# Keys pass: the whole transposed activations are written by the scalar engine from the transpose bank instead of being re-added by the Pool engine

A Trainium2 kernel in raw Bass, reviewed for correctness before it was run.

## The reference

~~~python
import numpy as np
import jax
import jax.numpy as jnp
def _softmax(x, axis=-1):
    return jax.nn.softmax(x, axis=axis)
def _gelu(x):
    return jax.nn.gelu(x, approximate=True)
def _silu(x):
    return jax.nn.silu(x)
def _sigmoid(x):
    return jax.nn.sigmoid(x)
def _layernorm(x, axis=-1, eps=1e-05):
    m = jnp.mean(x, axis=axis, keepdims=True)
    v = jnp.var(x, axis=axis, keepdims=True)
    return (x - m) / jnp.sqrt(v + eps)
def _scatter_add(tgt, idx, src, axis=0):
    return tgt.at[idx].add(src)
def _segment_sum(src, seg, n):
    return jax.ops.segment_sum(src, seg, n)
kernel_name = 'mk_prb_d1_jaxref_r2_1632b0'
def setup_inputs(seed: int=0):
    np.random.seed(seed)
    _w = jnp.asarray
    def _L0_attn_setup():
        import jax, jax.numpy as jnp
        import numpy as np
        B, S, D = (4, 2048, 512)
        H = 16
        K = D // H
        M = 128
        FF = 2048
        EPS = 1e-06
        def _layernorm(x, g, b):
            mu = jnp.mean(x, axis=-1, keepdims=True)
            var = jnp.mean(jnp.square(x - mu), axis=-1, keepdims=True)
            return (x - mu) * jax.lax.rsqrt(var + EPS) * g + b
        def _phi(u, omega):
            proj = jnp.einsum('bhsk,mk->bhsm', u, omega)
            sq = 0.5 * jnp.sum(u * u, axis=-1, keepdims=True)
            stab = jnp.max(proj, axis=-1, keepdims=True)
            m = jnp.asarray(M, u.dtype)
            return jnp.exp(proj - sq - stab) / jnp.sqrt(m) + 1e-06
        def _performer_attn(x, wq, wk, wv, wo, omega):
            q = jnp.einsum('bsd,dhk->bhsk', x, wq)
            k = jnp.einsum('bsd,dhk->bhsk', x, wk)
            v = jnp.einsum('bsd,dhk->bhsk', x, wv)
            scale = jnp.asarray(K, x.dtype) ** (-0.25)
            pq = _phi(q * scale, omega)
            pk = _phi(k * scale, omega)
            kv = jnp.einsum('bhsm,bhsk->bhmk', pk, v)
            z = jnp.sum(pk, axis=2)
            num = jnp.einsum('bhsm,bhmk->bhsk', pq, kv)
            den = jnp.einsum('bhsm,bhm->bhs', pq, z)
            out = num / den[..., None]
            out = out.transpose(0, 2, 1, 3).reshape(x.shape[0], x.shape[1], H * K)
            return out @ wo
        key = jax.random.key(seed)
        ks = jax.random.split(key, 12)
        s_in = 1.0 / np.sqrt(D)
        s_ff = 1.0 / np.sqrt(FF)
        return {'x': jax.random.normal(ks[0], (B, S, D), jnp.float32), 'wq': jax.random.normal(ks[1], (D, H, K), jnp.float32) * s_in, 'wk': jax.random.normal(ks[2], (D, H, K), jnp.float32) * s_in, 'wv': jax.random.normal(ks[3], (D, H, K), jnp.float32) * s_in, 'wo': jax.random.normal(ks[4], (H * K, D), jnp.float32) * s_in, 'omega': jax.random.normal(ks[5], (M, K), jnp.float32), 'ln1_g': jnp.ones((D,), jnp.float32), 'ln1_b': jnp.zeros((D,), jnp.float32), 'w1': jax.random.normal(ks[6], (D, FF), jnp.float32) * s_in, 'b1': jnp.zeros((FF,), jnp.float32), 'w2': jax.random.normal(ks[7], (FF, D), jnp.float32) * s_ff, 'b2': jnp.zeros((D,), jnp.float32), 'ln2_g': jnp.ones((D,), jnp.float32), 'ln2_b': jnp.zeros((D,), jnp.float32)}
    _L0_attn_in = _L0_attn_setup()
    def _L0_ffn_setup():
        import jax, jax.numpy as jnp
        import numpy as np
        DIM = 512
        def _reference_tuple_inner(x, W_r, W_k, W_v, mu_r, mu_k):
            B, T, C = x.shape
            x_prev = jnp.concatenate([jnp.zeros((B, 1, C), x.dtype), x[:, :-1, :]], axis=1)
            xr = mu_r * x + (1.0 - mu_r) * x_prev
            xk = mu_k * x + (1.0 - mu_k) * x_prev
            r = jax.nn.sigmoid(jnp.einsum('btc,dc->btd', xr, W_r))
            k = jnp.einsum('btc,dc->btd', xk, W_k)
            k_act = jnp.square(jax.nn.relu(k))
            out = r * jnp.einsum('btc,dc->btd', k_act, W_v)
            new_state = x[:, -1, :]
            return (out, new_state)
        key = jax.random.key(seed)
        ks = jax.random.split(key, 6)
        B, T, C = (8, 1024, DIM)
        x = jax.random.normal(ks[0], (B, T, C), dtype=jnp.float32)
        s = 1.0 / np.sqrt(C)
        W_r = jax.random.uniform(ks[1], (C, C), jnp.float32, -s, s)
        W_k = jax.random.uniform(ks[2], (C, C), jnp.float32, -s, s)
        W_v = jax.random.uniform(ks[3], (C, C), jnp.float32, -s, s)
        mu_r = jax.random.uniform(ks[4], (C,), jnp.float32)
        mu_k = jax.random.uniform(ks[5], (C,), jnp.float32)
        return {'x': x, 'W_r': W_r, 'W_k': W_k, 'W_v': W_v, 'mu_r': mu_r, 'mu_k': mu_k}
    _L0_ffn_in = _L0_ffn_setup()
    _d = {'L0_attn_x': _L0_attn_in['x'], 'L0_attn_wq': _L0_attn_in['wq'], 'L0_attn_wk': _L0_attn_in['wk'], 'L0_attn_wv': _L0_attn_in['wv'], 'L0_attn_wo': _L0_attn_in['wo'], 'L0_attn_omega': _L0_attn_in['omega'], 'L0_attn_ln1_g': _L0_attn_in['ln1_g'], 'L0_attn_ln1_b': _L0_attn_in['ln1_b'], 'L0_attn_w1': _L0_attn_in['w1'], 'L0_attn_b1': _L0_attn_in['b1'], 'L0_attn_w2': _L0_attn_in['w2'], 'L0_attn_b2': _L0_attn_in['b2'], 'L0_attn_ln2_g': _L0_attn_in['ln2_g'], 'L0_attn_ln2_b': _L0_attn_in['ln2_b'], 'L0_ffn_W_r': _L0_ffn_in['W_r'], 'L0_ffn_W_k': _L0_ffn_in['W_k'], 'L0_ffn_W_v': _L0_ffn_in['W_v'], 'L0_ffn_mu_r': _L0_ffn_in['mu_r'], 'L0_ffn_mu_k': _L0_ffn_in['mu_k']}
    _x0 = _d['L0_attn_x']
    _d['L0_attn_x'] = jax.random.normal(jax.random.fold_in(jax.random.key(seed), 1), (8, 1024, 512), dtype=_x0.dtype)
    del _x0
    return _d
def reference(L0_attn_x, L0_attn_wq, L0_attn_wk, L0_attn_wv, L0_attn_wo, L0_attn_omega, L0_attn_ln1_g, L0_attn_ln1_b, L0_attn_w1, L0_attn_b1, L0_attn_w2, L0_attn_b2, L0_attn_ln2_g, L0_attn_ln2_b, L0_ffn_W_r, L0_ffn_W_k, L0_ffn_W_v, L0_ffn_mu_r, L0_ffn_mu_k):
    def _L0_attn_ref(x, wq, wk, wv, wo, omega, ln1_g, ln1_b, w1, b1, w2, b2, ln2_g, ln2_b):
        import jax, jax.numpy as jnp
        import numpy as np
        B, S, D = (4, 2048, 512)
        H = 16
        K = D // H
        M = 128
        FF = 2048
        EPS = 1e-06
        def _layernorm(x, g, b):
            mu = jnp.mean(x, axis=-1, keepdims=True)
            var = jnp.mean(jnp.square(x - mu), axis=-1, keepdims=True)
            return (x - mu) * jax.lax.rsqrt(var + EPS) * g + b
        def _phi(u, omega):
            proj = jnp.einsum('bhsk,mk->bhsm', u, omega)
            sq = 0.5 * jnp.sum(u * u, axis=-1, keepdims=True)
            stab = jnp.max(proj, axis=-1, keepdims=True)
            m = jnp.asarray(M, u.dtype)
            return jnp.exp(proj - sq - stab) / jnp.sqrt(m) + 1e-06
        def _performer_attn(x, wq, wk, wv, wo, omega):
            q = jnp.einsum('bsd,dhk->bhsk', x, wq)
            k = jnp.einsum('bsd,dhk->bhsk', x, wk)
            v = jnp.einsum('bsd,dhk->bhsk', x, wv)
            scale = jnp.asarray(K, x.dtype) ** (-0.25)
            pq = _phi(q * scale, omega)
            pk = _phi(k * scale, omega)
            kv = jnp.einsum('bhsm,bhsk->bhmk', pk, v)
            z = jnp.sum(pk, axis=2)
            num = jnp.einsum('bhsm,bhmk->bhsk', pq, kv)
            den = jnp.einsum('bhsm,bhm->bhs', pq, z)
            out = num / den[..., None]
            out = out.transpose(0, 2, 1, 3).reshape(x.shape[0], x.shape[1], H * K)
            return out @ wo
        h = _performer_attn(x, wq, wk, wv, wo, omega)
        x = _layernorm(x + h, ln1_g, ln1_b)
        h2 = jax.nn.gelu(x @ w1 + b1, approximate=False) @ w2 + b2
        x = _layernorm(x + h2, ln2_g, ln2_b)
        return x
    def _L0_ffn_ref(x, W_r, W_k, W_v, mu_r, mu_k):
        import jax, jax.numpy as jnp
        import numpy as np
        DIM = 512
        def _reference_tuple_inner(x, W_r, W_k, W_v, mu_r, mu_k):
            B, T, C = x.shape
            x_prev = jnp.concatenate([jnp.zeros((B, 1, C), x.dtype), x[:, :-1, :]], axis=1)
            xr = mu_r * x + (1.0 - mu_r) * x_prev
            xk = mu_k * x + (1.0 - mu_k) * x_prev
            r = jax.nn.sigmoid(jnp.einsum('btc,dc->btd', xr, W_r))
            k = jnp.einsum('btc,dc->btd', xk, W_k)
            k_act = jnp.square(jax.nn.relu(k))
            out = r * jnp.einsum('btc,dc->btd', k_act, W_v)
            new_state = x[:, -1, :]
            return (out, new_state)
        return _reference_tuple_inner(x, W_r, W_k, W_v, mu_r, mu_k)[0]
    x = L0_attn_x
    xn = _layernorm(x, axis=-1)
    x = x + _L0_attn_ref(xn, L0_attn_wq, L0_attn_wk, L0_attn_wv, L0_attn_wo, L0_attn_omega, L0_attn_ln1_g, L0_attn_ln1_b, L0_attn_w1, L0_attn_b1, L0_attn_w2, L0_attn_b2, L0_attn_ln2_g, L0_attn_ln2_b) + _L0_ffn_ref(xn, L0_ffn_W_r, L0_ffn_W_k, L0_ffn_W_v, L0_ffn_mu_r, L0_ffn_mu_k)
    return x
_drawn_inputs = setup_inputs
def setup_inputs(seed=0):
    import zlib
    import numpy as np
    out = dict(_drawn_inputs(seed))
    spreads = {'L0_attn_ln1_g': (1.0, 0.2),
     'L0_attn_ln1_b': (0.0, 0.1),
     'L0_attn_b1': (0.0, 0.271),
     'L0_attn_b2': (0.0, 0.1),
     'L0_attn_ln2_g': (1.0, 0.2),
     'L0_attn_ln2_b': (0.0, 0.1)}
    factors = {'L0_ffn_W_r': 6.077, 'L0_ffn_mu_r': 8.0}
    for name, (base, spread) in spreads.items():
        noise = np.random.default_rng([zlib.crc32(name.encode()), seed]).standard_normal(out[name].shape)
        drawn = base * np.exp(spread * noise) if base else spread * noise
        out[name] = jnp.asarray(drawn.astype(out[name].dtype))
    for name, factor in factors.items():
        out[name] = (out[name] * factor).astype(out[name].dtype)
    return out
~~~

## The kernel before

This version passed the check below.

Parts that the change does not touch are left out, as marked.

~~~python
import concourse.bass as bass
from concourse import mybir
from contextlib import ExitStack
FP32 = mybir.dt.float32
FP32R = mybir.dt.float32r
ALU = mybir.AluOpType
ACT = mybir.ActivationFunctionType
AX = mybir.AxisListType
P = 128
D = 512
H = 16
KD = D // H
M = 128
FF = 2048
NC = D // P
HC = P // KD
FC = FF // P
TG = 2
GT = TG * P
W = D
USCALE = float(KD) ** -0.25
FLOOR = 1e-6 * float(M) ** 0.5
EPS0, EPS1 = 1e-5, 1e-6
TERMS = ((0, 0), (0, 1), (1, 0))
class Scope:
    def __init__(self, nc, name):
        self.nc, self.name, self.sems = nc, name, []
    def sbuf_tensor(self, name, shape, dt):
        return self.nc.sbuf_tensor(self.name + name, shape, dt)
    def psum_tensor(self, name, shape, dt):
        return self.nc.psum_tensor(self.name + name, shape, dt)
    def sem(self, name):
        self.sems.append(self.nc.alloc_semaphore(self.name + name))
# ... lines 34 to 38 left out
class Bank:
    def __init__(self, mem, ctx, name):
        self.t = ctx.enter_context(mem.psum_tensor(name, [P, W], FP32))
        self.full = mem.sem(name + "_full")
        self.free = mem.sem(name + "_free")
class Pair:
    def __init__(self, mem, ctx, name, shape):
        self.hi = ctx.enter_context(mem.sbuf_tensor(name + "_hi", shape, FP32R))
        self.lo = ctx.enter_context(mem.sbuf_tensor(name + "_lo", shape, FP32R))
# ... lines 48 to 58 left out
def product(pe, out, stationary, moving, start, stop):
# ... lines 60 to 62 left out
    return last
def halves(bank):
    return bank.t[:, :].rearrange("p (a n) -> p a n", a=2)
def by_head(bank):
# ... lines 67 to 76 left out
def split_weights(mem, ctx, name, weights, stages, banks=(), ident=None):
# ... lines 78 to 111 left out
    def hi(act, part=every):
        for n, src, dst, fill, _ in steps:
# ... lines 114 to 117 left out
            else:
                act.wait_ge(turned_full, fill + 1)
            act.activation(dst[0], src, ACT.Copy).then_inc(rounded, 1)
    def lo(dve, part=every):
        for k, (n, src, dst, _, _) in enumerate(steps):
            if n not in part:
# ... lines 124 to 127 left out
class Norm:
    def __init__(self, mem, ctx, name, eps):
        def sb(n, shape):
            return ctx.enter_context(mem.sbuf_tensor(f"{name}_{n}", shape, FP32))
# ... lines 132 to 145 left out
    def reduce(self, dve, g, tiles):
# ... lines 147 to 152 left out
        dve.wait_ge(c, g * n + 4)
        dve.tensor_scalar(self.base[:, :], self.mv[:, :, 1], self.eps, None, ALU.add).then_inc(c, 1)
        dve.tensor_scalar(self.negmean[:, :], self.mv[:, :, 0], -1.0, None, ALU.mult).then_inc(c, 1)
    def invert(self, pool, g):
# ... lines 157 to 163 left out
def keys_pass(nc, x, wq, wk, wv, omega, xn_d, xT_d, u_d, kv_d, z_d, n_batches, groups_per_batch):
    G = n_batches * groups_per_batch
    GB = groups_per_batch
# ... lines 167 to 169 left out
    with ctx:
        def sb(name, shape, dt=FP32):
            return ctx.enter_context(mem.sbuf_tensor(name, shape, dt))
# ... lines 173 to 215 left out
        flat = [e[t][:, :, :].rearrange("p c (a n) -> p (c a) n", a=1) for t in range(TG)]
        stages = [flat[n // 2][:, n % 2 * TG:n % 2 * TG + TG, :] for n in range(2 * TG)]
        stages += [pk_in for pk_in in (z_sum[:, 0:TG, :], z_sum[:, TG:NC, :])]
        halves_of = []
        for n, src in (("k", wk), ("q", wq), ("v", wv)):
            view = src.rearrange("(c p) h k -> p c (h k)", p=P)
            for c in range(0, NC, TG):
                halves_of.append((view[:, c:c + TG, :], w[n][:, c:c + TG, :], False))
        load_w, _, hi_w, lo_w, w_split, _ = split_weights(mem, ctx, "w1", halves_of, stages)
        n_w = len(halves_of)
        def matrix(n):
            return range(n * n_w // 3, (n + 1) * n_w // 3)
        def rows(j):
            return slice(j * KD, (j + 1) * KD)
        PE_BODY = [("proj", 0, 0), ("k", 0, 1), ("k", 1, 1), ("q", 0, 1), ("proj", 1, 0), ("turn_k", 0, 1),
                   ("q", 1, 1), ("v", 0, 1), ("turn_k", 1, 1), ("kv", 0, 0), ("v", 1, 1), ("kv", 1, 0), ("kv", 2, 0),
                   ("turn_x", 0, 2), ("kv", 3, 0), ("turn_x", 1, 2)]
        DVE_BODY = [("top", 0, 0), ("sq", 0, 1), ("pk", 0, 0), ("top", 1, 0), ("pk", 1, 0), ("turn_k", 0, 1),
                    ("pk", 2, 0), ("pk", 3, 0), ("pk", 4, 0), ("stats", 0, 2), ("pk", 5, 0), ("kv", 0, 0),
                    ("turn_k", 1, 1), ("pk", 6, 0), ("kv", 1, 0), ("pk", 7, 0), ("sq", 1, 1), ("kv", 2, 0),
                    ("turn_x", 0, 2), ("v_out", 0, 1), ("kv", 3, 0), ("turn_x", 1, 2), ("v_out", 1, 1)]
        ACT_BODY = [("k", 0, 1), ("exp", 0, 0), ("exp", 1, 0), ("exp", 2, 0), ("exp", 3, 0), ("hi", 0, 0),
                    ("k", 1, 1), ("hi", 1, 0), ("q", 0, 1), ("hi", 2, 0), ("turn_k", 0, 1), ("hi", 3, 0),
                    ("exp", 4, 0), ("hi", 4, 0), ("exp", 5, 0), ("q", 1, 1), ("hi", 5, 0), ("exp", 6, 0),
                    ("turn_k", 1, 1), ("hi", 6, 0), ("exp", 7, 0), ("hi", 7, 0), ("norm", 0, 2), ("turn_x", 0, 2),
                    ("v_out", 0, 1), ("turn_x", 1, 2), ("v_out", 1, 1)]
        POOL_BODY = [("z", 0, 0), ("z", 1, 0), ("z", 2, 0), ("z", 3, 0), ("stats", 0, 2), ("z", 4, 0),
                     ("whole", 0, 1), ("z", 5, 0), ("z", 6, 0), ("z", 7, 0)]
        SP_BODY = [("x", 0, 2), ("whole", 0, 1), ("q", 1, 1), ("norm", 0, 2), ("sums", 0, 0)]
        HEAD = [("x", 0, 0), ("stats", 0, 0), ("norm", 0, 0), ("turn_x", 0, 0), ("turn_x", 1, 0), ("x", 0, 1),
                ("whole", 0, 0), ("weights", 0, 0), ("weights", 1, 0), ("k", 0, 0), ("weights", 2, 0), ("k", 1, 0),
                ("stats", 0, 1), ("sq", 0, 0), ("q", 0, 0), ("norm", 0, 1), ("sq", 1, 0), ("q", 1, 0),
                ("turn_k", 0, 0), ("turn_k", 1, 0), ("v", 0, 0), ("v_out", 0, 0), ("v", 1, 0), ("v_out", 1, 0),
                ("turn_x", 0, 1), ("turn_x", 1, 1)]
        def run(eng, do, order):
            def body(g, b, i):
                for job, n, lead in order:
                    if isinstance(g, int) and g + lead >= G:
                        continue
                    if job == "sums" and i != GB - 1:
                        continue
                    do(job, n, g + lead, b, (i + lead) % GB)
            for job, n, g in HEAD:
                do(job, n, g, 0, g)
            for b in range(n_batches):
                for i in range(GB):
                    body(b * GB + i, b, i)
        block = ctx.enter_context(nc.Block())
        @block.sync
        def _(sp):
            for j in range(HC):
                sp.dma_start(om4[:, j * KD:(j + 1) * KD], omega).then_inc(omega_loaded, 16)
            def do(job, n, g, b, i):
                if job == "x":
                    wait(sp, xn_ready, TG * g)
                    sp.dma_start(xin[:, :, :], x_g[g]).then_inc(x_loaded, 16)
                    if isinstance(g, int) and g == 0:
                        load_w(sp)
                if job == "norm":
                    sp.wait_ge(xn_ready, TG * g + TG)
                    sp.dma_start(xn_g[g], xn[:, :, :]).then_inc(xn_stored, 16)
                if job == "whole":
                    wait_alone(sp, xT_whole_ready, g + 1, sp_passed)
                    sp.dma_start(xT_d[g], xT_whole[:, :, :]).then_inc(xT_stored, 16)
                if job == "q" and n == 1:
                    for t in range(TG):
                        sp.wait_ge(dense[t].free, 3 * g + 2)
                    sp.dma_start(u_g[g], uq[:, :, :]).then_inc(u_stored, 16)
                if job == "sums":
                    wait_alone(sp, z_added[1], NC * g + NC, sp_passed)
                    wait_alone(sp, kv.free, NC * g + NC, sp_passed)
                    sp.dma_start(z_d[b], z_sum[:, :, :]).then_inc(sums_stored, 16)
                    own = kv_sum[:, :, :].rearrange("p n (q a m) -> p (n q) a m", q=2, a=2)
                    for a in range(2):
                        half = slice(a * 2 * KD, (a + 1) * 2 * KD)
                        sp.dma_start(kv_d[b][half, :, :], own[half, :, a, :]).then_inc(sums_stored, 16)
            run(sp, do, SP_BODY)
            sp.wait_ge(xn_stored, 16 * G)
            sp.wait_ge(xT_stored, 16 * G)
            sp.wait_ge(u_stored, 16 * G)
            sp.wait_ge(sums_stored, 48 * n_batches)
        @block.gpsimd
        def _(pool):
            make_identity(pool, ident, ident_made)
            norm.init(pool)
            def do(job, n, g, b, i):
                if job == "stats":
                    norm.invert(pool, g)
                if job == "whole":
                    pool.wait_ge(turn.free, 4 * g + 2)
                    wait(pool, xT_stored, 16 * g)
                    pool.tensor_tensor(xT_whole[:, :, :], f32(xT.hi[:, :, :]), f32(xT.lo[:, :, :]), ALU.add)\
                        .then_inc(xT_whole_ready, 1)
                if job == "z":
                    t, c = n // NC, n % NC
                    if i == 0 and t == 0:
                        if c == 0:
                            wait(pool, sums_stored, b * 48)
                        wait_alone(pool, e_ready[t], NC * g + c + 1, pool_passed)
                        pool.tensor_copy(z_sum[:, c, :], e[t][:, c, :]).then_inc(z_added[t], 1)
                    else:
                        wait(pool, z_added[1 - t], NC * (g + t - 1) + c + 1)
                        pool.wait_ge(e_ready[t], NC * g + c + 1)
                        pool.tensor_tensor(z_sum[:, c, :], z_sum[:, c, :], e[t][:, c, :], ALU.add)\
                            .then_inc(z_added[t], 1)
            run(pool, do, POOL_BODY)
        @block.scalar
        def _(act):
            act.wait_ge(omega_turned, 1)
            act.activation(omT.hi[:, :], kv.t[:, 0:M], ACT.Copy).then_inc(omega_rounded, 1)
            def do(job, n, g, b, i):
                if job == "weights":
                    hi_w(act, matrix(n))
                if job == "norm":
                    act.wait_ge(norm.ready, g + 1)
                    wait(act, turn.full, 4 * g - 2)
                    wait(act, xn_stored, 16 * g)
                    for t in range(TG):
                        act.activation(xn[:, t, :], xin[:, t, :], ACT.Identity, bias=norm.shift[:, t:t + 1],
                                       scale=norm.rstd[:, t:t + 1]).then_inc(xn_ready, 1)
                if job == "turn_x":
                    wait(act, xT_whole_ready, g)
                    act.wait_ge(turn.full, 4 * g + n + 1)
                    for t in range(TG):
                        wait(act, dense[t].full, 3 * g)
                    act.activation(xT.hi[:, 2 * n:2 * n + 2, :], halves(turn), ACT.Copy).then_inc(xT_hi, 1)
                if job == "q":
                    act.wait_ge(dense[n].full, 3 * g + 2)
                    wait(act, u_stored, 16 * g)
                    act.activation(uq[:, n, :], dense[n].t[:, :], ACT.Copy, scale=USCALE).then_inc(dense[n].free, 1)
                if job == "k":
                    act.wait_ge(dense[n].full, 3 * g + 1)
                    wait(act, turn.full, 4 * g)
                    wait(act, sq_ready[n], g)
                    act.activation(uk[:, n, :], dense[n].t[:, :], ACT.Copy, scale=USCALE)
                    act.activation(squares[n][:, :], dense[n].t[:, :], ACT.Square, scale=USCALE)\
                        .then_inc(dense[n].free, 1)
                if job == "v_out":
                    act.wait_ge(dense[n].full, 3 * g + 3)
                    wait(act, kv.full, NC * (g - 1))
                    act.activation(v_part[i % 2][:, n, :, 0, :], by_head(dense[n].t), ACT.Copy).then_inc(v_hi, 1)
                if job == "turn_k":
                    for j in range(HC):
                        wait(act, feat[j].full, TG * g)
                    act.wait_ge(turn.full, 4 * g + 3 + n)
                    act.activation(kT.hi[:, 2 * n:2 * n + 2, :], halves(turn), ACT.Copy).then_inc(kT_hi, 1)
                if job == "exp":
                    t, c = n // NC, n % NC
                    if c == 0:
                        act.wait_ge(below_ready, TG * g + t + 1)
                    if isinstance(g, int) and g == 0 and c == 0:
                        act.wait_ge(w_split, n_w)
                    wait(act, pk_ready[t], NC * (g - 1) + c + 1)
                    wait(act, z_added[t], NC * (g - 1) + c + 1)
# ... lines 370 to 374 left out
                if job == "hi":
                    t, c = n // NC, n % NC
                    wait(act, kv.full, NC * (g - 1) + c + 1)
                    act.wait_ge(e_ready[t], NC * g + c + 1)
                    act.activation(pk[t].hi[:, c, :], e[t][:, c, :], ACT.Copy, bias=FLOOR).then_inc(pk_hi[t], 1)
            run(act, do, ACT_BODY)
        @block.vector
        def _(dve):
            dve.wait_ge(omega_rounded, 1)
            dve.tensor_tensor(omT.lo[:, :], kv.t[:, 0:M], f32(omT.hi[:, :]), ALU.subtract).then_inc(omega_ready, 1)
            def do(job, n, g, b, i):
                if job == "weights":
# ... lines 387 to 391 left out
                if job == "turn_x":
                    dve.wait_ge(xT_hi, 2 * g + n + 1)
                    dve.tensor_tensor(xT.lo[:, 2 * n:2 * n + 2, :], halves(turn),
                                      f32(xT.hi[:, 2 * n:2 * n + 2, :]), ALU.subtract).then_inc(turn.free, 1)
                if job == "v_out":
                    dve.wait_ge(v_hi, TG * g + n + 1)
# ... lines 398 to 403 left out
                if job == "sq":
                    dve.wait_ge(dense[n].free, 3 * g + 1)
                    wait(dve, below_ready, TG * (g - 1) + n + 1)
                    dve.tensor_reduce(sq[:, n, :], squares[n][:, :].rearrange("p (h k) -> p h k", h=H), AX.X,
                                      ALU.add).then_inc(sq_ready[n], 1)
                if job == "top":
                    t = TG * g + n
# ... lines 411 to 423 left out
                                             in1=f32(pk[t].hi[:, c, :]), op0=ALU.add, op1=ALU.subtract)\
                        .then_inc(pk_ready[t], 1)
                if job == "kv":
                    if i == 0 and n == 0:
                        wait(dve, sums_stored, b * 48)
                    dve.wait_ge(kv.full, NC * g + n + 1)
                    wait(dve, kv.free, NC * (g - 1) + n + 1)
                    if i == 0:
                        dve.tensor_copy(kv_sum[:, n, :], kv.t[:, :]).then_inc(kv.free, 1)
                    else:
                        dve.tensor_tensor(kv_sum[:, n, :], kv.t[:, :], kv_sum[:, n, :], ALU.add).then_inc(kv.free, 1)
            run(dve, do, DVE_BODY)
        @block.tensor
        def _(pe):
            pe.wait_ge(omega_loaded, 16 * HC)
            pe.wait_ge(ident_made, 2)
            pe.transpose(kv.t[:, 0:P], om4[:, :], ident[:, :]).then_inc(omega_turned, 1)
            pe.wait_ge(omega_ready, 1)
            def do(job, n, g, b, i):
                if job in ("turn_x", "turn_k"):
                    src, fill = (xn, 4 * g + n) if job == "turn_x" else (uk, 4 * g + 2 + n)
                    if job == "turn_x":
                        pe.wait_ge(xn_ready, TG * g + TG)
                    else:
                        for t in range(TG):
                            pe.wait_ge(dense[t].free, 3 * g + 1)
                    wait(pe, turn.free, fill)
                    for c in range(2):
                        for t in range(TG):
                            last = pe.transpose(turn.t[:, c * GT + t * P:c * GT + (t + 1) * P],
                                                src[:, t, (2 * n + c) * P:(2 * n + c + 1) * P], ident[:, :])
                    last.then_inc(turn.full, 1)
                if job in ("q", "k", "v"):
                    k = "kqv".index(job)
                    if isinstance(g, int) and g == 0:
                        pe.wait_ge(w_split, (k + 1) * (n_w // 3))
                    pe.wait_ge(turn.free, 4 * g + 2)
                    wait(pe, dense[n].free, 3 * g + k)
                    for c in range(NC):
                        last = product(pe, dense[n].t[:, :], xT[:, c, n * P:(n + 1) * P], w[job][:, c, :],
                                       start=c == 0, stop=c == NC - 1)
                    last.then_inc(dense[n].full, 1)
                if job == "proj":
                    pe.wait_ge(turn.free, 4 * g + 4)
                    wait(pe, e_ready[1 - n], NC * g + NC if n == 1 else NC * g)
                    for c in range(NC):
                        for k, (x_, y_) in enumerate(TERMS):
                            for j in range(HC):
                                last = pe.matmul(feat[j].t[:, c * M:(c + 1) * M],
                                                 kT[rows(j), c, n * P:(n + 1) * P][x_], omT[rows(j), :][y_],
                                                 start=k == 0, stop=k == 2)
                                if c == NC - 1 and k == 2:
                                    last.then_inc(feat[j].full, 1)
                if job == "kv":
                    wait(pe, kv.free, NC * g + n)
# ... lines 479 to 491 left out
def attend_pass(nc, wo, omega, ln1_g, ln1_b, w_r, w_k, w_v, mu_r, mu_k, xn_d, xT_d, u_d, kv_d, z_d, y_d, r_d,
                den_d, rden_d, n_batches, groups_per_batch):
    G = n_batches * groups_per_batch
    GB = groups_per_batch
    S = GB * GT
# ... lines 497 to 499 left out
    with ctx:
        def sb(name, shape, dt=FP32):
            return ctx.enter_context(mem.sbuf_tensor(name, shape, dt))
# ... lines 503 to 540 left out
        turn = ctx.enter_context(mem.psum_tensor("turn", [P, W], FP32))
# ... lines 542 to 591 left out
        PE_BODY = [("max", 0, 0), ("z", 0, 0), ("num", 3, -1), ("k", 0, 0), ("max", 1, 0), ("z", 1, 0), ("k", 1, 0),
# ... lines 593 to 595 left out
        DVE_BODY = [("top", 0, 0), ("top", 1, 0), ("z", 1, 0), ("below", 0, 0), ("recip", 0, -1), ("mix", 0, 1),
# ... lines 597 to 599 left out
        ACT_BODY = [("num", 3, -1), ("norm", 0, -2), ("k", 0, 0), ("z", 1, 0), ("k", 1, 0), ("below", 0, 0),
# ... lines 601 to 603 left out
        POOL_BODY = [("diff", 0, 1), ("k", 0, 0), ("norm", 0, -2), ("k", 1, 0), ("mix", 0, 1), ("oT", 0, -1),
                     ("mix", 1, 1), ("stats", 0, -1)]
        SP_BODY = [("load_x", 0, 1), ("z", 0, 0), ("den_store", 0, -1), ("den_load", 0, -1), ("z", 1, 0),
                   ("rden_store", 0, -1), ("xb", 0, -1), ("rep_load", 0, -1), ("store_y", 0, -2), ("store_r", 0, 0),
                   ("kv", 0, 0), ("sq", 1, 1)]
        HEAD = [("load_x", 0), ("weights", 0), ("diff", 0), ("weights", 1), ("mix", 0), ("weights", 2), ("turn_q", 0),
                ("weights", 3), ("turn_q", 1), ("weights", 4), ("sq", 0), ("weights", 5), ("mix", 1), ("weights", 6),
                ("sq", 1), ("weights", 7)]
        OF_BATCH = ("z", "kv")
# ... lines 613 to 629 left out
        def _(sp):
# ... lines 631 to 634 left out
            sp.wait_ge(carried, 1)
            sp.dma_start(xT[:, :, 1:1 + GT], xT_d[0]).then_inc(x_loaded, 16)
            load_w(sp, range(2, 3))
            sp.dma_start(z_in[:, :, :], z_d[0][:, 0:2, :]).then_inc(z_loaded, 16)
# ... lines 639 to 644 left out
            def do(job, n, g, b, i):
                if job == "sq" and n == 1:
                    sp.wait_ge(q_turned, 2 * g + 2)
                    wait_alone(sp, squared, TG * g + TG, sp_passed)
                    sp.dma_start(uq[:, :, :], u_g[after(g, G)]).then_inc(q_loaded, 16)
                if job == "load_x" and not (isinstance(g, int) and g == 0):
                    wait_alone(sp, carried, g + 1, sp_passed)
                    sp.dma_start(xT[:, :, 1:1 + GT], xT_d[g]).then_inc(x_loaded, 16)
                if job == "z" and n == 0:
                    wait_alone(sp, z_turned, 2 * b + 1, sp_passed)
                    sp.dma_start(z_in[:, :, :], z_d[b][:, 2:4, :]).then_inc(z_loaded, 16)
                if job == "z" and n == 1:
                    wait_alone(sp, z_turned, 2 * b + 2, sp_passed)
                    sp.dma_start(kv_in, kv_d[b]).then_inc(kv_loaded, 16)
                if job == "kv":
                    wait_alone(sp, kv_turned, b + 1, sp_passed)
                    sp.dma_start(z_in[:, :, :], z_d[after(b, n_batches)][:, 0:2, :]).then_inc(z_loaded, 16)
                if job == "den_store":
                    wait_alone(sp, num.free, NC * g + NC, sp_passed)
                    for pp in range(2):
                        row = pair_of(2 * pp)[1]
                        sp.dma_start(den_d[g][pp], raw[row:row + 2, :, pp * GT:(pp + 1) * GT]).then_inc(den_stored, 16)
                if job == "den_load":
                    wait_alone(sp, den_stored, 32 * g + 32, sp_passed)
                    wait(sp, rden_ready, g)
                    sp.dma_start(den[:, :], den_d[g].rearrange("s a c (q n) -> (s a c q) n", n=2 * KD // 2))\
                        .then_inc(den_loaded, 16)
                if job == "rden_store":
                    wait_alone(sp, rden_ready, g + 1, sp_passed)
                    sp.dma_start(rden_d[g].rearrange("s a c (q n) -> (s a c q) n", n=2 * KD // 2), rden[:, :])\
                        .then_inc(rden_stored, 16)
                if job == "rep_load":
                    wait_alone(sp, rden_stored, 16 * g + 16, sp_passed)
                    wait(sp, oT_ready, g)
                    for j in range(HC):
# ... lines 680 to 682 left out
                if job == "xb":
# ... lines 684 to 686 left out
                    if not (isinstance(g, int) and g == 0):
                        wait_alone(sp, wo_free[1], g, sp_passed)
                    sp.dma_start(xb[:, :, :], xn_g[g]).then_inc(xb_loaded, 16)
                if job == "store_r":
# ... lines 691 to 702 left out
        def _(pool):
# ... lines 704 to 709 left out
            pool.tensor_tensor(fold[:, :].rearrange("p (a k) -> p a k", a=2), parts[:, :, 0, :], parts[:, :, 1, :],
                               ALU.add).then_inc(ones_made, 1)
            for k, at in enumerate(j * (KD + 1) + s * H for j in range(HC) for s in range(2)):
                pool.wait_ge(mask_made, k + 1)
                pool.tensor_tensor(mask[:, :], mask[:, :], ident[:, at:at + HC * (NC - 1) + 1:HC], ALU.add)\
                    .then_inc(mask_made, 1)
            pool.memset(f32(kvz.hi[:, :, :, :]), 0.0).then_inc(kvz_cleared, 1)
            pool.memset(f32(kvz.lo[:, :, :, :]), 0.0).then_inc(kvz_cleared, 1)
            def do(job, n, g, b, i):
                if job == "diff":
# ... lines 720 to 738 left out
                if job == "norm":
                    if isinstance(g, int) and g == 0:
                        pool.wait_ge(consts_loaded, 16 * 4)
                    for t in range(TG):
                        pool.wait_ge(y_ready, TG * g + t + 1)
                        pool.tensor_tensor(y[:, t, :], y[:, t, :], gain[:, :], ALU.mult).then_inc(gained, 1)
                        pool.wait_ge(gained, TG * g + t + 1)
                        pool.tensor_tensor(y[:, t, :], y[:, t, :], offset[:, :], ALU.add).then_inc(offsets, 1)
            run(pool, do, POOL_BODY)
        @block.scalar
        def _(act):
            act.wait_ge(omega_turned, 1)
            act.activation(omT.hi[:, :], num.t[:, 0:M], ACT.Copy).then_inc(omega_rounded, 1)
            def exps(cc, j, g):
                act.wait_ge(feat[j].full, 4 * g + 3 + cc)
                act.activation(feat[j].t[:, :], feat[j].t[:, :], ACT.Exp).then_inc(e_ready[j], 1)
            def round_up(cc, j, g):
                act.wait_ge(e_ready[j], 2 * g + cc + 1)
                wait(act, num.full, NC * g + 2 * cc)
                act.activation(pT[j].hi[:, :], feat[j].t[:, :], ACT.Copy, bias=FLOOR).then_inc(pT_hi[j], 1)
            def do(job, n, g, b, i):
                if job == "weights":
# ... lines 761 to 767 left out
                if job == "turn_q":
                    act.wait_ge(q_turned, 2 * g + n + 1)
                    for j in range(HC):
                        wait(act, feat[j].full, 4 * g - 1 + n)
                    act.activation(qT.hi[:, 2 * n:2 * n + 2, :], turn_halves, ACT.Copy).then_inc(qT_hi, 1)
                if job == "below":
                    act.wait_ge(below_turned, g + 1)
                    for j in range(HC):
                        wait(act, feat[j].full, 4 * g)
                    act.activation(belowT[:, :], turn[:, 0:GT], ACT.Copy).then_inc(belowT_ready, 1)
                if job == "exp":
                    exps(n, 0, g)
# ... lines 780 to 787 left out
                if job == "num":
                    act.wait_ge(num.full, NC * g + n + 1)
                    wait(act, o_ready, 2 * g)
                    wait(act, den_stored, 32 * g)
                    act.activation(raw[:, n, :], num.t[:, :], ACT.Copy).then_inc(num.free, 1)
                if job == "oT":
                    act.wait_ge(o_ready, 2 * g + 2)
                    for t in range(TG):
                        wait(act, wo_full[t], g)
                    act.activation(oT.hi[:, :, :], o[:, :, :], ACT.Copy).then_inc(oT_hi, 1)
                if job == "mix":
                    act.wait_ge(mix_full, 2 * g + n + 1)
                    for t in range(TG):
                        wait(act, (k_full, r_full)[n][t], g)
                    act.activation(mix[n].hi[:, :, :], mixed[:, :, :], ACT.Copy).then_inc(mix_hi, 1)
                if job == "r":
                    act.wait_ge(r_full[n], g + 1)
# ... lines 805 to 808 left out
                if job == "k":
                    act.wait_ge(k_full[n], g + 1)
                    wait(act, ka_ready, 2 * g + n - 1)
                    act.activation(act_k2[n][:, :, :], halves(gated[n]), ACT.Relu).then_inc(k_free[n], 1)
                    act.wait_ge(k_free[n], g + 1)
                    act.activation(act_k2[n][:, :, :], act_k2[n][:, :, :], ACT.Square).then_inc(act_k2_ready, 1)
                    for t in range(TG):
                        wait(act, out_full[t], g)
                    act.wait_ge(act_k2_ready, 2 * g + n + 1)
                    act.activation(ka.hi[:, 2 * n:2 * n + 2, :], act_k2[n][:, :, :], ACT.Copy).then_inc(ka_hi, 1)
                if job == "norm":
                    act.wait_ge(norm.ready, g + 1)
# ... lines 821 to 832 left out
                if job == "kv":
                    act.wait_ge(kv_turned, b + 1)
                    own = turn[:, :].rearrange("p (c j k) -> p c j k", c=NC, j=HC)
                    for j in range(HC):
                        at = pair_of(j)[0]
                        act.activation(kvz.hi[:, :, j, at:at + KD], own[:, :, j, :], ACT.Copy).then_inc(kvz_hi, 1)
            run(act, do, ACT_BODY)
        @block.vector
        def _(dve):
            dve.memset(xT[:, :, 0:1], 0.0).then_inc(carried, 1)
            dve.wait_ge(omega_rounded, 1)
            dve.tensor_tensor(omT.lo[:, :], num.t[:, 0:M], f32(omT.hi[:, :]), ALU.subtract).then_inc(omega_ready, 1)
            dve.wait_ge(mask_made, 2 * HC + 1)
            dve.tensor_copy(pick[:, :, :], mask[:, :].unsqueeze(2).broadcast_to([P, NC, M])).then_inc(pick_ready, 1)
            def do(job, n, g, b, i):
                if job == "weights":
                    lo_w(dve, (n,))
                if job == "sq":
                    dve.wait_ge(squared, TG * g + n + 1)
                    dve.tensor_reduce(sq[:, n, :, :], squares[:, :].rearrange("p (c h k) -> p c h k", c=NC, h=HC), AX.X,
                                      ALU.add).then_inc(sq_ready, 1)
                if job == "turn_q":
                    dve.wait_ge(qT_hi, 2 * g + n + 1)
                    dve.tensor_tensor(qT.lo[:, 2 * n:2 * n + 2, :], turn_halves, f32(qT.hi[:, 2 * n:2 * n + 2, :]),
                                      ALU.subtract).then_inc(q_split, 1)
                if job == "mix":
# ... lines 859 to 867 left out
                    if n == 1 and i == GB - 1:
                        dve.wait_ge(mix_full, 2 * g + 2)
                        dve.memset(xT[:, :, 0:1], 0.0).then_inc(carried, 1)
                    elif n == 1:
                        dve.wait_ge(mix_full, 2 * g + 2)
                        dve.tensor_copy(xT[:, :, 0:1], xT[:, :, GT:GT + 1]).then_inc(carried, 1)
                if job == "top":
                    for j in range(HC):
# ... lines 876 to 907 left out
                if job == "out":
                    dve.wait_ge(out_full[n], g + 1)
                    dve.scalar_tensor_tensor(out=gate[:, n, :], in0=gate[:, n, :], scalar=1.0, in1=gated[n].t[:, :],
                                             op0=ALU.add, op1=ALU.mult).then_inc(out_free[n], 1)
                if job == "wo":
                    dve.wait_ge(wo_full[n], g + 1)
# ... lines 914 to 942 left out
        def _(pe):
# ... lines 944 to 949 left out
            def do(job, n, g, b, i):
# ... lines 951 to 1016 left out
                if job == "wo":
                    pe.wait_ge(oT_ready, g + 1)
                    pe.wait_ge(out_free[n], min(g + 2, G) if isinstance(g, int) else g + 2)
                    for c in range(NC):
                        last = product(pe, gated[n].t[:, :], oT[:, c, n * P:(n + 1) * P], w["o"][:, c, :],
# ... lines 1022 to 1068 left out
def feed_forward_pass(nc, x, w1, b1, w2, b2, ln2_g, ln2_b, y_d, r_d, out, n_groups):
    G = n_groups
    x_g, y_g, r_g, out_g = by_group(x), by_group(y_d), by_group(r_d), by_group(out)
    NH = FC // 2
    HB = 4
    mem = Scope(nc, "ffn_")
    ctx = ExitStack()
    with ctx:
        def sb(name, shape, dt=FP32):
            return ctx.enter_context(mem.sbuf_tensor(name, shape, dt))
# ... lines 1079 to 1120 left out
        BODY = ([("w1", 0, 0), ("w1", 1, 0), ("w1", 2, 0), ("base", 0, 0)]
# ... lines 1122 to 1142 left out
        def _(sp):
            sp.dma_start(y[:, :, :], y_g[0]).then_inc(y_loaded, 16)
            def do(job, n, g):
# ... lines 1146 to 1155 left out
                if job == "base":
                    for m in range(2):
                        sp.wait_ge(turn[m].full, g + 1)
                    wait_alone(sp, yb_ready, g + 1, sp_passed)
                    sp.dma_start(y[:, :, :], y_g[after(g, G)]).then_inc(y_loaded, 16)
                    wait_alone(sp, base_ready, g, sp_passed)
                    wait(sp, stored, 16 * g)
                    if isinstance(g, int) and g == 0:
# ... lines 1164 to 1173 left out
        def _(pool):
# ... lines 1175 to 1177 left out
            def do(job, n, g):
                if job == "base":
                    pool.wait_ge(y_loaded, 16 * g + 16)
                    wait(pool, sum_ready, TG * g)
                    pool.tensor_tensor(yb[:, :, :], y[:, :, :], bias2[:, :].unsqueeze(1).broadcast_to([P, TG, D]),
                                       ALU.add).then_inc(yb_ready, 1)
                if job == "end":
                    norm.invert(pool, g)
# ... lines 1186 to 1189 left out
                    pool.tensor_tensor(s[:, :, :], s[:, :, :], offset[:, :].unsqueeze(1).broadcast_to([P, TG, D]),
                                       ALU.add).then_inc(offsets, 1)
                    pool.wait_ge(offsets, g + 1)
                    pool.wait_ge(base_ready, g + 1)
                    pool.tensor_tensor(x_in[:, :, :], s[:, :, :], x_in[:, :, :], ALU.add).then_inc(done, 1)
            run(pool, do)
        @block.scalar
        def _(act):
            def do(job, n, g):
                if job == "weights":
                    for k in (2 * n, 2 * n + 1):
                        act.wait_ge(loaded[k % ns], 16 * (k // ns + 1))
                        act.activation(pieces[k][1][0], stage(k), ACT.Copy).then_inc(rounded, 1)
                if job == "turn":
                    for m in range(HB):
                        wait(act, hidden[m].full, (NH // HB) * g)
                    for m in range(2):
                        act.wait_ge(turn[m].full, g + 1)
                        act.activation(yT.hi[:, 2 * m:2 * m + 2, :], halves(turn[m]), ACT.Copy).then_inc(yT_hi, 1)
                if job == "w1":
                    bank = hidden[n % HB]
# ... lines 1211 to 1213 left out
                    prev = n - 2 if n >= 2 else n - 2 + NH
                    wait(act, h_ready[prev % HB], (NH // HB) * g + (prev // HB + 1 if n >= 2 else 0))
                    for a in range(2):
                        last = act.activation(hid[n % 2][:, a, :], bank.t[:, a * GT:(a + 1) * GT], ACT.Gelu,
# ... lines 1218 to 1223 left out
                    else:
                        act.wait_ge(used[n % HB], (NH // HB - 1) * g + n // HB)
                    act.activation(hT[n % HB].hi[:, :, :], hid[n % 2][:, :, :], ACT.Copy).then_inc(h_hi[n % 2], 1)
                if job == "end":
                    act.wait_ge(norm.ready, g + 1)
# ... lines 1229 to 1306 left out
def performer_and_gated_block(nc, x, wq, wk, wv, wo, omega, ln1_g, ln1_b, w1, b1, w2, b2, ln2_g, ln2_b,
                              w_r, w_k, w_v, mu_r, mu_k, out):
    B, S, _ = x.shape
# ... lines 1310 to 1313 left out
    xn_d = nc.dram_tensor("xn_d", rows, FP32, kind="Internal").ap()
    xT_d = nc.dram_tensor("xT_d", [n_groups, P, NC, GT], FP32, kind="Internal").ap()
    u_d = nc.dram_tensor("u_d", rows, FP32, kind="Internal").ap()
    y_d = nc.dram_tensor("y_d", rows, FP32, kind="Internal").ap()
    r_d = nc.dram_tensor("r_d", rows, FP32, kind="Internal").ap()
    kv_d = nc.dram_tensor("kv_d", [B, P, H // 2, M], FP32, kind="Internal").ap()
    z_d = nc.dram_tensor("z_d", [B, P, NC, HC * M], FP32, kind="Internal").ap()
    keys_pass(nc, x_rows, wq, wk, wv, omega, xn_d, xT_d, u_d, kv_d, z_d, B, S // GT)
    den_d = nc.dram_tensor("den_d", [n_groups, 2, 2, NC, GT], FP32, kind="Internal").ap()
    rden_d = nc.dram_tensor("rden_d", [n_groups, 2, 2, NC, GT], FP32, kind="Internal").ap()
# ... lines 1324 to 1326 left out
_INS = ['L0_attn_x', 'L0_attn_wq', 'L0_attn_wk', 'L0_attn_wv', 'L0_attn_wo', 'L0_attn_omega', 'L0_attn_ln1_g',
        'L0_attn_ln1_b', 'L0_attn_w1', 'L0_attn_b1', 'L0_attn_w2', 'L0_attn_b2', 'L0_attn_ln2_g', 'L0_attn_ln2_b',
        'L0_ffn_W_r', 'L0_ffn_W_k', 'L0_ffn_W_v', 'L0_ffn_mu_r', 'L0_ffn_mu_k']
_OUTS = [((8, 1024, 512), 'float32')]
def kernel(**inputs):
# ... lines 1332 to 1337 left out
    for name in _INS:
        a = _np.ascontiguousarray(inputs[name])
        arrays[f"in_{name}_dram"] = a
        args.append(nc.dram_tensor(f"in_{name}_dram", a.shape, _mybir.dt.from_np(a.dtype), kind="ExternalInput").ap())
    for i, (shape, dtype) in enumerate(_OUTS):
        dt = _mybir.dt.from_np(_np.dtype(dtype))
        args.append(nc.dram_tensor(f"out_{i}_dram", shape, dt, kind="ExternalOutput").ap())
# ... lines 1345 to 1349 left out
~~~

## The change

The keys pass stores the transposed normalised activations to `xT_d` for the later pass. Until now Pool rebuilt them by adding `xT.hi` and `xT.lo`. The change takes that addition off Pool and has the scalar engine copy each half of `xT_whole` straight out of the `turn` bank, right after it has rounded `xT.hi`. `xT_whole_ready` now counts two per group, the wait on SP is adjusted to match, and PE gets new waits on it.

~~~diff
--- before.py
+++ after.py
@@ -239,9 +239,9 @@
                     ("exp", 4, 0), ("hi", 4, 0), ("exp", 5, 0), ("q", 1, 1), ("hi", 5, 0), ("exp", 6, 0),
                     ("turn_k", 1, 1), ("hi", 6, 0), ("exp", 7, 0), ("hi", 7, 0), ("norm", 0, 2), ("turn_x", 0, 2),
                     ("v_out", 0, 1), ("turn_x", 1, 2), ("v_out", 1, 1)]
         POOL_BODY = [("z", 0, 0), ("z", 1, 0), ("z", 2, 0), ("z", 3, 0), ("stats", 0, 2), ("z", 4, 0),
-                     ("whole", 0, 1), ("z", 5, 0), ("z", 6, 0), ("z", 7, 0)]
+                     ("z", 5, 0), ("z", 6, 0), ("z", 7, 0)]
         SP_BODY = [("x", 0, 2), ("whole", 0, 1), ("q", 1, 1), ("norm", 0, 2), ("sums", 0, 0)]
         HEAD = [("x", 0, 0), ("stats", 0, 0), ("norm", 0, 0), ("turn_x", 0, 0), ("turn_x", 1, 0), ("x", 0, 1),
                 ("whole", 0, 0), ("weights", 0, 0), ("weights", 1, 0), ("k", 0, 0), ("weights", 2, 0), ("k", 1, 0),
                 ("stats", 0, 1), ("sq", 0, 0), ("q", 0, 0), ("norm", 0, 1), ("sq", 1, 0), ("q", 1, 0),
@@ -274,9 +274,9 @@
                 if job == "norm":
                     sp.wait_ge(xn_ready, TG * g + TG)
                     sp.dma_start(xn_g[g], xn[:, :, :]).then_inc(xn_stored, 16)
                 if job == "whole":
-                    wait_alone(sp, xT_whole_ready, g + 1, sp_passed)
+                    wait_alone(sp, xT_whole_ready, 2 * g + 2, sp_passed)
                     sp.dma_start(xT_d[g], xT_whole[:, :, :]).then_inc(xT_stored, 16)
                 if job == "q" and n == 1:
                     for t in range(TG):
                         sp.wait_ge(dense[t].free, 3 * g + 2)
@@ -300,13 +300,8 @@
             norm.init(pool)
             def do(job, n, g, b, i):
                 if job == "stats":
                     norm.invert(pool, g)
-                if job == "whole":
-                    pool.wait_ge(turn.free, 4 * g + 2)
-                    wait(pool, xT_stored, 16 * g)
-                    pool.tensor_tensor(xT_whole[:, :, :], f32(xT.hi[:, :, :]), f32(xT.lo[:, :, :]), ALU.add)\
-                        .then_inc(xT_whole_ready, 1)
                 if job == "z":
                     t, c = n // NC, n % NC
                     if i == 0 and t == 0:
                         if c == 0:
@@ -333,13 +328,14 @@
                     for t in range(TG):
                         act.activation(xn[:, t, :], xin[:, t, :], ACT.Identity, bias=norm.shift[:, t:t + 1],
                                        scale=norm.rstd[:, t:t + 1]).then_inc(xn_ready, 1)
                 if job == "turn_x":
-                    wait(act, xT_whole_ready, g)
                     act.wait_ge(turn.full, 4 * g + n + 1)
                     for t in range(TG):
                         wait(act, dense[t].full, 3 * g)
                     act.activation(xT.hi[:, 2 * n:2 * n + 2, :], halves(turn), ACT.Copy).then_inc(xT_hi, 1)
+                    wait(act, xT_stored, 16 * g)
+                    act.activation(xT_whole[:, 2 * n:2 * n + 2, :], halves(turn), ACT.Copy).then_inc(xT_whole_ready, 1)
                 if job == "q":
                     act.wait_ge(dense[n].full, 3 * g + 2)
                     wait(act, u_stored, 16 * g)
                     act.activation(uq[:, n, :], dense[n].t[:, :], ACT.Copy, scale=USCALE).then_inc(dense[n].free, 1)
@@ -447,8 +443,12 @@
                     else:
                         for t in range(TG):
                             pe.wait_ge(dense[t].free, 3 * g + 1)
                     wait(pe, turn.free, fill)
+                    if job == "turn_x":
+                        wait(pe, xT_whole_ready, 2 * g if n == 0 else 2 * g + 1)
+                    elif n == 0:
+                        pe.wait_ge(xT_whole_ready, 2 * g + 2)
                     for c in range(2):
                         for t in range(TG):
                             last = pe.transpose(turn.t[:, c * GT + t * P:c * GT + (t + 1) * P],
                                                 src[:, t, (2 * n + c) * P:(2 * n + c + 1) * P], ident[:, :])
~~~

## The check

The check is the build for the chip, then a run in the instruction-level simulator with its race detector on. The run must end, and the outputs must be finite and agree with the reference within bounds. The ways it can end:

A. it passes
B. a data race: two accesses to the same memory (SBUF, PSUM or DRAM) that nothing orders, a PSUM bank conflict among them
C. a semaphore race: a wait that different increments can meet, or an increment or clear that is not ordered with a wait and can change what the wait sees
D. deadlock or hang: instructions wait on each other for ever, whether the build finds the cycle, the simulator stops, or the run times out
E. NaN or inf turns up in an output or on the way
F. wrong values: finite, but they differ from the reference by more than the check allows
G. a read of memory that was never written or still holds another tile's data, or an access out of bounds
H. the build refuses the kernel: no space, an operand or instruction that the hardware rules do not allow, or a check of the builder such as low-precision accumulation
I. the chip stops the program with an error

## The review, before the run

**The `turn` bank: three engines (least trust).**
- PE fills `turn.t`. ACT reads it into `xT.hi` and raises `xT_hi`.
- DVE waits `dve.wait_ge(xT_hi, 2 * g + n + 1)`, reads `halves(turn)` for the subtraction and raises `turn.free`.
- Before the change this chain was strictly serial: PE, ACT, DVE, PE.
- Now ACT reads `halves(turn)` a second time, after the instruction that raises `xT_hi`. Its only wait in between is `wait(act, xT_stored, 16 * g)`.

For g=0, n=0 that wait is for 0, and nothing requires waiting there. DVE is released at `xT_hi` = 1 for its read of all 128 partitions and 512 columns. ACT goes straight on to its own read of the same 128 partitions and 512 columns.

For g=1 and later, `xT_stored` has normally been reached well before, so the same overlap recurs. No semaphore orders the two reads: ACT does not wait on `turn.free`, and DVE does not wait on `xT_whole_ready`.

The bytes are only read, so there is no ordinary read/write race. But the Trainium skill's PSUM page says ScalarE and VectorE reads of one bank and quadrant collide, reads against reads included, and return wrong data. A detector that works by bank would report this pair. One that needs a write in the pair would not.

**PE refilling `turn`.** Safe.
- `turn_x` n=0 waits for `2 * g`, `turn_x` n=1 for `2 * g + 1`, and `turn_k` n=0 for `2 * g + 2`. Each is exactly the number of whole copies made so far.
- `turn_k` n=1 follows n=0 in PE order.
- `wait(pe, turn.free, fill)` still covers DVE.

**`xT_whole`.** Safe.
- ACT writes group g after `xT_stored` reaches 16g, so the previous store has landed.
- SP stores after `xT_whole_ready` reaches 2g+2, so both halves are written.
- Only ACT raises `xT_whole_ready`, and only one store is in flight on `xT_stored`.

**`xT.hi` and `xT.lo` after the dropped wait.** Safe.
- Pool no longer reads them.
- DVE's read of the old `xT.hi` is covered because ACT waits `turn.full` 4g+n+1, which PE raises only after `turn.free` reaches 4g+n.
- The matmul reads are covered by `wait(act, dense[t].full, 3 * g)`. DVE's write of `xT.lo` follows that through `xT_hi`.

**Deadlock.** None found.
- In HEAD, ACT finishes `turn_x` for group 0. SP stores `whole` 0, and ACT's `turn_x` for group 1 finds `xT_stored` at 16.
- In body g, ACT's `turn_x` for g+2 needs 16(g+2), which SP's `whole` for g+1 gives. That store needs 2g+4 copies, complete at the end of body g-1 (the end of HEAD when g=0).
- SP's `whole` comes before `q`, `norm` and `sums` in its body, so it does not wait for later ACT work.
- With G=32 the totals are 64 increments and 32 stores, matching `sp.wait_ge(xT_stored, 16 * G)`.

**Pool.** HEAD still names `("whole", 0, 0)`, and Pool now has no branch for it, which is harmless. The `z` job has its own waits. Its first use of `z_sum`, also a weight stage, is behind `e_ready`, which ACT raises only after `w_split`.

**Shapes and numerics.** `xT_whole[:, 2 * n:2 * n + 2, :]` and `halves(turn)` are both [128, 2, 256]. A direct fp32 copy is at least as accurate as hi + lo. Both halves are written before the store, so nothing is read uninitialised. No space is added.

The doubt that remains is whether the detector counts two reads of one bank by different engines. Every visible PSUM handover whose ordering is shown runs one engine after the other. The new read breaks that habit.

A 0.29, B 0.63, C 0.02, D 0.02, E 0.005, F 0.01, G 0.01, H 0.01, I 0.005.

Forecast: B

## The result

The version failed with a data race.

~~~text
PsumBankConflict: PSUM bank conflict (core 0): DVE READ(keys_turn) and the earlier Activation READ(keys_turn) both use PSUM bank 2, partitions 0-31, and nothing orders them: the earlier instruction is Activation instruction #5 and engine DVE is only synchronized with Activation instructions through #4. Two engines may not access one 2048-byte PSUM bank within the same 32-partition quadrant at the same time, reads included and whether or not their bytes overlap (here partitions 0-127 on Activation and 0-127 on DVE): the bank is one single-ported RAM per partition and the hardware does not arbitrate. On trn2 the NEFF runs to completion and NRT reports TRAINIUM_NC_ERROR_TYPE_PSUM_COLLISION (NRT_EXEC_COMPLETED_WITH_ERR, code 1004), a colliding read can return corrupted data and a colliding Activation or DVE write is mostly dropped; measured for every pairing of a PE write, an Activation read or write and a DVE read or write in one block, clean across quadrants and across banks. Order the two with a semaphore wait, or put them on different banks. (neuron-cc's scheduler fences such pairs, in a pass concourse does not run; Tile serializes the accesses to each PSUM bank.)
Prior Instruction I-1393 : ACT Activation out=[dt.float32@keys_xT_whole_set:[[1024, 128], [1, 512]]] in=[dt.float32@keys_turn_set:[[512, 128], [1, 512]], 0, 1, 0] func=ActivationFunctionType.Copy  update:S[keys_xT_whole_ready]++1
Current Instruction I-5369 : DVE TensorTensor wait:S[keys_xT_hi]>=1 out=[dt.float32r@keys_xT_lo_set:[[1024, 128], [1, 512]]] in=[dt.float32@keys_turn_set:[[512, 128], [1, 512]], dt.float32@keys_xT_hi_set:[[1024, 128], [1, 512]]] op=AluOpType.subtract  update:S[keys_turn_free]++1
~~~

## The repair

A later version passed the same check. Against the failing version:

~~~diff
--- before.py
+++ after.py
@@ -326,21 +326,21 @@
                     wait(act, turn.full, 4 * g - 2)
                     wait(act, xn_stored, 16 * g)
                     for t in range(TG):
                         act.activation(xn[:, t, :], xin[:, t, :], ACT.Identity, bias=norm.shift[:, t:t + 1],
                                        scale=norm.rstd[:, t:t + 1]).then_inc(xn_ready, 1)
                 if job == "turn_x":
                     act.wait_ge(turn.full, 4 * g + n + 1)
                     for t in range(TG):
                         wait(act, dense[t].full, 3 * g)
-                    act.activation(xT.hi[:, 2 * n:2 * n + 2, :], halves(turn), ACT.Copy).then_inc(xT_hi, 1)
                     wait(act, xT_stored, 16 * g)
                     act.activation(xT_whole[:, 2 * n:2 * n + 2, :], halves(turn), ACT.Copy).then_inc(xT_whole_ready, 1)
+                    act.activation(xT.hi[:, 2 * n:2 * n + 2, :], halves(turn), ACT.Copy).then_inc(xT_hi, 1)
                 if job == "q":
                     act.wait_ge(dense[n].full, 3 * g + 2)
                     wait(act, u_stored, 16 * g)
                     act.activation(uq[:, n, :], dense[n].t[:, :], ACT.Copy, scale=USCALE).then_inc(dense[n].free, 1)
                 if job == "k":
                     act.wait_ge(dense[n].full, 3 * g + 1)
                     wait(act, turn.full, 4 * g)
                     wait(act, sq_ready[n], g)
                     act.activation(uk[:, n, :], dense[n].t[:, :], ACT.Copy, scale=USCALE)
~~~

## Why

**The fault.** The `turn` bank is handed along a chain: PE fills it, ACT reads it, DVE reads it, and PE fills it again. The signal from ACT to DVE is `xT_hi`. The change puts a second ACT read of the bank behind that signal:

`act.activation(xT.hi[:, 2 * n:2 * n + 2, :], halves(turn), ACT.Copy).then_inc(xT_hi, 1)`
`wait(act, xT_stored, 16 * g)`
`act.activation(xT_whole[:, 2 * n:2 * n + 2, :], halves(turn), ACT.Copy).then_inc(xT_whole_ready, 1)`

DVE waits only for `dve.wait_ge(xT_hi, 2 * g + n + 1)` and then reads `halves(turn)` for the subtraction. Once `xT_hi` has risen, ACT's second copy and DVE's subtraction may run at the same time. Both cover partitions 0-127 and all 512 columns of the bank.

**How the message comes about.** The reported DVE instruction waits for `xT_hi` >= 1. Since 2g+n+1 = 1, that is g=0, n=0, in HEAD.

ACT's activations up to that point can be counted:
- one copy into `omT.hi`;
- two into `xn` in `norm` of group 0;
- the copy into `xT.hi`;
- the copy into `xT_whole`.

Counting from 1, the copy into `xT.hi` is #4 and the copy into `xT_whole` is #5. That fits "only synchronized with Activation instructions through #4", and the printed prior instruction does write `keys_xT_whole`. For g=0 the wait between the two copies is for 0, so it holds nothing back.

Later groups have the same gap. `xT_stored` is raised by the store to DRAM and is not tied to DVE's read. The run reported only the first pair.

**What orders the other accesses.** PE's waits on `xT_whole_ready` keep PE from refilling the bank under ACT's second read. They order PE behind ACT and say nothing to DVE. No DVE line that is shown waits on `xT_whole_ready`, and the tool found DVE ordered only through #4.

**The repair.** It moves one line: the copy into `xT.hi`, with its `.then_inc(xT_hi, 1)`, now follows the copy into `xT_whole`. The increment that releases DVE then sits on ACT's last read of the bank. The tool counts synchronisation with an engine "through" an instruction, so waiting on the later copy covers the earlier one.

In every group DVE now reads after both ACT reads. ACT's next read of the bank waits on `turn.full`, which PE raises only after DVE has raised `turn.free`. This cures the overlap; it does not merely quiet the detector.

The same pattern was already in job `"k"`. There `uk` is copied from `dense[n].t` with no increment, and the following `Square` carries `.then_inc(dense[n].free, 1)`.

As a side effect, `wait(act, xT_stored, 16 * g)` now stands before the copy into `xT.hi`, so that copy also waits for the store.

**What has nothing to do with it.** The removed Pool job, the SP count `2 * g + 2` and PE's new waits are the same in the failing and the passing version. After the repair PE's waits look implied by `turn.free`, since for a `turn_x` fill DVE raises it only after both copies. Dropping them was not run.

**Not settled.** Having DVE wait on `xT_whole_ready` before its subtraction should also order the pair; this was not run. How large the overlap would be in time, and what the repair costs or gains, is not shown.

## On a chip

Yes, it could do harm: the Trainium skill's PSUM page reports measured trn2 collisions between a ScalarE read and a VectorE read of one bank and quadrant, ending with status 1004 and mostly wrong data for the colliding readers. Here that could corrupt `xT_whole` or `xT.lo` whenever the two reads overlap in time. This kernel was not run on a chip, so how often they would overlap is not shown.

## The review in hindsight

The review was right. The deciding step was to ask what DVE is released by and what ACT still does afterwards: "No semaphore orders the two reads: ACT does not wait on `turn.free`, and DVE does not wait on `xT_whole_ready`." It also named g=0, n=0, where the wait on `xT_stored` is for 0, and that is the trip the tool reported.

It kept 0.29 on a pass because it could not tell whether the detector counts two reads of one bank. That doubt concerned the tool and not the kernel, and the review had already cited the PSUM page saying that reads collide with reads.

One statement is weaker than the rest: "`xT_stored` has normally been reached well before" for later groups is a guess about timing. The argument did not need it, since nothing ties that semaphore to DVE's read.

## What to carry to other kernels

When a second read of a PSUM bank is added on one engine, find the increment that hands the bank to the next engine, and check that it sits on the last access and not an earlier one. Two reads count: ScalarE and VectorE reading one bank in the same 32-partition quadrant must be ordered even though nothing is written. A new wait that protects the bank from PE's refill does not order the two readers with each other, so check every pair of engines on the bank separately.
